# A change to a kernel

A Trainium2 kernel in raw Bass. Each change is traced through the code before it is run; then its result is given, and at the end why.

## The inputs

From the reference program:

~~~python
kernel_name = 'mk_macaron_d2_jaxref_r8_8a33c1'
~~~

The reference program's inputs, by name, type and shape:

~~~text
L0_attn_x: float32 [4, 512, 128]
L0_attn_in_proj_w: float32 [512, 128]
L0_attn_conv_w: float32 [256, 1, 4]
L0_attn_conv_b: float32 [256]
L0_attn_x_proj_w: float32 [33, 256]
L0_attn_dt_proj_w: float32 [256, 1]
L0_attn_dt_proj_b: float32 [256]
L0_attn_A_log: float32 [256, 16]
L0_attn_D: float32 [256]
L0_attn_out_proj_w: float32 [128, 256]
L0_ffn_w1_w: float32 [512, 128]
L0_ffn_w1_s: float32 [512]
L0_ffn_w2_w: float32 [512, 128]
L0_ffn_w2_s: float32 [512]
L0_ffn_h1_w: float32 [512, 512]
L0_ffn_h1_s: float32 [512]
L0_ffn_h2_w: float32 [512, 512]
L0_ffn_h2_s: float32 [512]
L0_ffn_w3_w: float32 [128, 512]
L0_ffn_w3_s: float32 [128]
L1_attn_Wq: float32 [128, 1024]
L1_attn_bq: float32 [1024]
L1_attn_Wkv: float32 [128, 256]
L1_attn_bkv: float32 [256]
L1_attn_Wo: float32 [1024, 128]
L1_ffn_gate_w: float32 [64, 128]
L1_ffn_gate_bias: float32 [64]
L1_ffn_Wg: float32 [64, 88, 128]
L1_ffn_Wu: float32 [64, 88, 128]
L1_ffn_Wd: float32 [64, 128, 88]
L1_ffn_Sg: float32 [176, 128]
L1_ffn_Su: float32 [176, 128]
L1_ffn_Sd: float32 [128, 176]
~~~

## The kernel

This version passes the check below. Parts that the changes do not touch are left out, as marked.

~~~python
from contextlib import ExitStack
import numpy as np
import concourse.bass as bass
from concourse import mybir
P = 128
T = 512
NB = 4
NT = T * NB
HID = 512
HC = HID // P
DS = 16
MC = 2
HEADS = 8
E, I = 64, 88
# ... lines 15 to 36 left out
def program(nc, d):
    ctx = ExitStack()
    with ctx:
        def keeper(stack):
            return lambda name, shape, dt=F32: stack.enter_context(nc.sbuf_tensor(name, shape, dt))
        def sem(name):
            return ctx.enter_context(nc.semaphore(name))
# ... lines 44 to 55 left out
        with ExitStack() as layer:
# ... lines 57 to 65 left out
            with ExitStack() as s:
                fb = keeper(s)
                m_raw = fb("m_raw", [P, 2 * T])
                dt_b = m_raw[:, :].rearrange("p (m t) -> p m t", m=MC)
# ... lines 70 to 74 left out
                xc = fb("xc", [P, MC, NT])
                sz = fb("sz", [P, MC, NT])
                dt = fb("dt", [P, MC, NT])
                du = fb("du", [P, MC, NT])
                g_hi = fb("g_hi", [P, MC, T], F32R)
                g_lo = fb("g_lo", [P, MC, T], F32R)
# ... lines 81 to 86 left out
        with ExitStack() as layer:
# ... lines 88 to 110 left out
            with ExitStack() as s:
                fb = keeper(s)
                xb_hi, xb_lo = fb("xb_hi", [P, T], F32R), fb("xb_lo", [P, T], F32R)
                k_hi, k_lo = fb("k_hi", [P, T], F32R), fb("k_lo", [P, T], F32R)
                v_hi, v_lo = fb("v_hi", [P, 4, P], F32R), fb("v_lo", [P, 4, P], F32R)
                kv32 = fb("kv32", [P, 2, T])
                q32 = fb("q32", [P, 2, T])
                q_hi, q_lo = fb("q_hi", [P, 2, T], F32R), fb("q_lo", [P, 2, T], F32R)
                p32 = fb("p32", [P, 4, T])
                pt_hi, pt_lo = fb("pt_hi", [P, 3, T], F32R), fb("pt_lo", [P, 3, T], F32R)
                o_hi, o_lo = fb("o_hi", [P, 2, T], F32R), fb("o_lo", [P, 2, T], F32R)
                st = fb("st", [P, 2, 4, 4])
                maskr, idr = fb("maskr", [P, P], F32R), fb("idr", [P, P], F32R)
        ps = ctx.enter_context(nc.psum_tensor("ps", [P, 8, T], F32))
        ident = const[:, K_ID:K_ID + P]
        loaded = sem("loaded")
        ffn_in = [sem(f"ffn_in{k}") for k in range(3)]
        ones_set = sem("ones_set")
        w_split = sem("w_split")
        w_hi_c = sem("w_hi_c")
        w_split_c = sem("w_split_c")
        stored = sem("stored")
        phase_end = sem("phase_end")
        a_in, a_hi, a_lo = sem("a_in"), sem("a_hi"), sem("a_lo")
        class Signals:
            def __init__(self, sems, base):
                self.sems, self.base = sems, base
            def __getitem__(self, name):
                return self.sems[name]
            def __call__(self, name, n):
# ... lines 141 to 147 stand in the diff
        F1, F2 = group("ffn", {"gate": 4 * NB, "up": 4 * NB, "silu": 4 * NB, "hidden": 4 * NB, "mid": 8 * NB, "gelu": 8 * NB,
                               "hid_hi": 12 * NB, "hid_lo": 12 * NB, "out": NB, "x_new": NB}, 2)
        E1, E2 = group("moe", {"raw_in0": 32 * PAIRS, "raw_in1": 32 * PAIRS, "small_in": 32, "small_hi": 2, "small_lo": 2,
# ... lines 151 to 163 stand in the diff
        def start_phase(eng, k):
            eng.wait_ge(phase_end, 4 * k)
        def cut(b):
            return slice(b * T, (b + 1) * T)
        def mm3(pe, out, w_hi, w_lo, x_hi, x_lo, start, stop):
            pe.matmul(out, w_hi, x_hi, start=start, stop=False, skip_group_check=True)
            pe.matmul(out, w_hi, x_lo, start=False, stop=False, skip_group_check=True)
            return pe.matmul(out, w_lo, x_hi, start=False, stop=stop, skip_group_check=True)
        def split_hi(act, hi, full):
            return act.activation(hi, full, ACT.Identity)
        def split_lo(eng, lo, full, hi):
            return eng.tensor_tensor(lo, full, hi.bitcast(F32), ALU.subtract)
        def ln_pe(pe, L):
            def mean(b):
                pe.matmul(ps[:, b, :], mean_w[:, :], x[:, cut(b)], start=True, stop=True).then_inc(L["mean"], 1)
            def var(b):
                pe.wait_ge(*L("squared", b + 1))
                pe.matmul(ps[:, 4 + b, :], mean_w[:, :], ln_t[:, cut(b)], start=True, stop=True).then_inc(L["var"], 1)
            mean(0)
            mean(1)
# ... lines 184 to 191 left out
        def ln_dve(dve, L):
# ... lines 193 to 195 left out
            def normalise(b):
                dve.wait_ge(*L("dev", b + 1))
                dve.reciprocal(ln_t[:, cut(b)], ln_t[:, cut(b)]).then_inc(L["inv"], 1)
                dve.wait_ge(*L("inv", b + 1))
# ... lines 200 to 233 left out
        def ffn_pe(pe, S, L):
            banks_free(pe, L)
            with pe.Fori(0, NB) as i:
                blk = bass.ds(i * T, T)
                pe.wait_ge(*L("xn_lo", i + 1))
                for o in range(HC):
# ... lines 240 to 242 left out
                    if o == 3:
                        pe.wait_ge(*S("x_new", i))
# ... lines 245 to 273 left out
                        act.activation(f_h[:, o, :], ps[:, bank + o, :], ACT.Gelu, scale=cols[:, c0 + o:c0 + o + 1]).then_inc(S["gelu"], 1)
        def ffn_dve(dve, S):
            def split(i, layer_, o):
                q = 4 * layer_ + o
                dve.tensor_copy(hid_hi[:, layer_, o, :], f_h[:, o, :]).then_inc(S["hid_hi"], 1)
                dve.wait_ge(*S("hid_hi", 12 * i + q + 1))
                split_lo(dve, hid_lo[:, layer_, o, :], f_h[:, o, :], hid_hi[:, layer_, o, :]).then_inc(S["hid_lo"], 1)
            with dve.Fori(0, NB) as i:
                blk = bass.ds(i * T, T)
                for o in range(HC):
                    dve.wait_ge(*S("up", 4 * i + o + 1))
                    dve.wait_ge(*S("silu", 4 * i + o + 1))
                    dve.scalar_tensor_tensor(f_h[:, o, :], ps[:, 4 + o, :], cols[:, C_W2 + o:C_W2 + o + 1], f_s[:, o, :],
                                             ALU.mult, ALU.mult).then_inc(S["hidden"], 1)
                    dve.wait_ge(*S("hidden", 4 * i + o + 1))
                    split(i, 0, o)
                for layer_ in (1, 2):
                    for o in range(HC):
                        dve.wait_ge(*S("gelu", 8 * i + 4 * (layer_ - 1) + o + 1))
                        split(i, layer_, o)
# ... lines 294 to 347 stand in the diff
        def mix_act(act):
# ... lines 349 to 367 stand in the diff
                    act.wait_ge(phase_end, 4)
                    act.activation(dt[:, m, blk], ps[:, 5, :], ACT.Identity, scale=cols[:, C_DTW + m:C_DTW + m + 1],
# ... lines 370 to 397 stand in the diff
            dve.tensor_copy(sel_bc[:, :, :], const[:, K_ID32:K_ID32 + 2 * DS].unsqueeze(2).broadcast_to([P, 2 * DS, P]))\
                .then_inc(M["sel_set"], 1)
# ... lines 400 to 466 stand in the diff
        def moe_pe(pe, S, L):
            pe.wait_ge(*S("small_lo", 1))
            banks_free(pe, L)
            for t in range(NTT):
                pe.wait_ge(*L("xn_lo", t // 4 + 1))
                tt = slice(t * P, (t + 1) * P)
                r = slice(S_R, S_R + E)
                out = ps[:, 6 + t // 8, (t % 8) * E:(t % 8 + 1) * E]
                pe.matmul(out, xn_hi[:, tt], sh[:, r], start=True, stop=False, skip_group_check=True)
                pe.matmul(out, xn_hi[:, tt], sl[:, r], start=False, stop=False, skip_group_check=True)
                last = pe.matmul(out, xn_lo[:, tt], sh[:, r], start=False, stop=True, skip_group_check=True)
                if t % 8 == 7:
                    last.then_inc(S["logits"], 1)
            pe.wait_ge(*S("small_lo", 2))
            def gate_up(t, gh, gl, uh, ul, b, rows_):
                pe.wait_ge(*S("silu", t))
                mm3(pe, ps[0:rows_, 4, :], gh, gl, xn_hi[:, cut(b)], xn_lo[:, cut(b)], True, True).then_inc(S["gate"], 1)
                pe.wait_ge(*S("gated", t))
                mm3(pe, ps[0:rows_, 5, :], uh, ul, xn_hi[:, cut(b)], xn_lo[:, cut(b)], True, True).then_inc(S["up"], 1)
            def down(t, dh, dl, b, start, stop, rows_):
# ... lines 487 to 496 left out
            def expert_gate_up(i, j):
                c, b = j // NB, j % NB
                t = PER * i + SHARED + j
                if b == 0:
                    pe.wait_ge(*S("w_lo", 4 * i + 2 * c + 1))
# ... lines 502 to 504 left out
            def expert_down(i, j, stop):
                c, b = j // NB, j % NB
                if b == 0:
                    pe.wait_ge(*S("w_lo", 4 * i + 2 * c + 2))
# ... lines 509 to 537 left out
        def moe_act_tiles(act, S):
# ... lines 539 to 542 left out
            def gate_up_high(i, c, read):
                act.wait_ge(*S(f"raw_in{c}", 32 * i + 32))
                act.wait_ge(*S("spread", read))
                act.activation(eh[:, c, 1:4, :], e_raw[:, c, 1:4, :], ACT.Identity).then_inc(S["w_hi"], 1)
            def down_high(i, c, read):
                act.wait_ge(*S("down", read))
                act.activation(eh[:, c, 0, :], e_raw[:, c, 0, :], ACT.Identity).then_inc(S["w_hi"], 1)
            def silu(t, buf, rows_):
                act.wait_ge(*S("gate", t + 1))
                if not (isinstance(t, int) and t < 4):
                    act.wait_ge(*S("gated", t - 3))
# ... lines 554 to 592 left out
        def moe_pool_tiles(pool, S):
            def gate_up_low(i, c):
                pool.wait_ge(*S("w_hi", 4 * i + 2 * c + 1))
                split_lo(pool, el[:, c, 1:3, :], e_raw[:, c, 1:3, :], eh[:, c, 1:3, :]).then_inc(S["w_lo"], 1)
            def down_low(i, c):
                pool.wait_ge(*S("w_hi", 4 * i + 2 * c + 2))
                split_lo(pool, el[:, c, 0, :], e_raw[:, c, 0, :], eh[:, c, 0, :]).then_inc(S["w_lo"], 1)
# ... lines 600 to 620 left out
        def moe_dve(dve, S):
# ... lines 622 to 648 left out
            one = [s_.unsqueeze(2) for s_ in small]
# ... lines 650 to 687 left out
            def gate(t, buf, rows_):
# ... lines 689 to 692 left out
                dve.tensor_tensor(e_p[0:rows_, buf % 2, :], e_s[0:rows_, buf, :], ps[0:rows_, 5, :], ALU.mult).then_inc(S["gated"], 1)
                dve.wait_ge(*S("gated", t + 1))
# ... lines 695 to 705 left out
            for b in range(NB):
                dve.wait_ge(*S("down", SHARED + PER * (PAIRS - 1) + NB + b + 1))
                dve.scalar_tensor_tensor(x[:, cut(b)], ps[:, b, :], 0.5, x[:, cut(b)], ALU.mult, ALU.add).then_inc(S["x_new"], 1)
        def moe_load_small(sp, S):
            sp.dma_start(s_raw[:, :], d["l1_small"]).then_inc(S["small_in"], 16)
            sp.dma_start(sd_raw[:, :, :], d["sd"]).then_inc(S["small_in"], 16)
        def moe_load(sp, S):
            def chunk(i, c):
                sp.dma_start(e_raw[:, c, 0:3, :], d["experts"][bass.ds(2 * i + c, 1)].rearrange("a p k n -> p (a k) n"))\
                    .then_inc(S[f"raw_in{c}"], 16)
                sp.dma_start(e_raw[:, c, 3, :], d["pick"][bass.ds(2 * i + c, 1)].rearrange("a p n -> p (a n)"))\
                    .then_inc(S[f"raw_in{c}"], 16)
            chunk(0, 0)
            chunk(0, 1)
            with sp.Fori(0, PAIRS - 1) as i:
                for c in range(2):
                    sp.wait_ge(*S("w_lo", 4 * i + 2 * c + 2))
                    chunk(i + 1, c)
        SCALE = float(P) ** -0.5
        S_AT = {0: (1, 384), 1: (2, 0), 2: (1, 0), 3: (0, 0)}
        PT_AT = {0: (3, 0), 1: (4, 0), 2: (2, 256), 3: (4, 384)}
        def scores_at(r):
            bank, lo = S_AT[r]
            return ps[:, bank, lo:lo + P * (r + 1)]
        S_BANKS = ((3,), (2, 0), (1,))
        PT_UNITS = ((3, 0, T), (4, 0, T), (2, 256, 256))
        PT_PART = {0: (0, 0), 1: (1, 0), 2: (2, 0), 3: (1, 384)}
        def pt_psum(unit):
            bank, lo, n = PT_UNITS[unit]
            return ps[:, bank, lo:lo + n]
        def pt_at(kb):
            bank, lo = PT_AT[kb]
# ... lines 738 to 752 stand in the diff
                        out = scores_at(r)
                        pe.matmul(out, q_hi[:, h % 2, q], k_hi[:, 0:n], start=True, stop=False, skip_group_check=True)
                        pe.matmul(out, q_hi[:, h % 2, q], k_lo[:, 0:n], start=False, stop=False, skip_group_check=True)
                        pe.matmul(out, q_lo[:, h % 2, q], k_hi[:, 0:n], start=False, stop=False, skip_group_check=True)
# ... lines 757 to 793 stand in the diff
                for t in range(4):
                    tt = slice(t * P, (t + 1) * P)
                    out = ps[:, 6, tt]
                    pe.matmul(out, xb_hi[:, tt], ah[:, w], start=True, stop=False, skip_group_check=True)
# ... lines 798 to 807 stand in the diff
                        q_proj(i, h + 1)
                    turn(i, h)
                    if h + 1 < HEADS:
                        score(i, h + 1)
                    if h:
                        out_proj(i, h - 1)
                    values(i, h)
                out_proj(i, HEADS - 1)
# ... lines 816 to 837 stand in the diff
                for h in range(HEADS):
                    if h:
                        o_high(h - 1)
# ... lines 841 to 848 stand in the diff
                o_high(HEADS - 1)
        def att_dve(dve, L):
            dve.tensor_copy(idr[:, :], ident).then_inc(A["mask"], 1)
            dve.tensor_copy(maskr[:, :], const[:, K_MASK:K_MASK + P]).then_inc(A["mask"], 1)
            pe_t = const[:, K_PE:K_PE + T]
# ... lines 854 to 880 stand in the diff
                maxima(0)
                for h in range(HEADS):
                    if h:
# ... lines 884 to 912 stand in the diff
        def _(sp):
            sp.dma_start(x[:, 0:T], d["x"][:, 0:T]).then_inc(loaded, 16)
            sp.dma_start(x[:, T:NT], d["x"][:, T:NT]).then_inc(loaded, 16)
            sp.dma_start(cols[:, :], d["cols"]).then_inc(loaded, 16)
            for k in range(3):
                w = slice(FFN_CUTS[k], FFN_CUTS[k + 1])
# ... lines 919 to 924 stand in the diff
            moe_load_small(sp, E1)
            sp.dma_start(a_raw[:, :], d["attn"]).then_inc(a_in, 16)
            moe_load(sp, E1)
            start_phase(sp, 5)
            moe_load_small(sp, E2)
            moe_load(sp, E2)
            start_phase(sp, 6)
            sp.dma_start(d["out"], x[:, :]).then_inc(stored, 16)
# ... lines 933 to 938 stand in the diff
            pe.wait_ge(w_split, 4)
            ffn_pe(pe, F1, LN[0])
            end_phase(pe)
            start_phase(pe, 1)
            ln_pe(pe, LN[1])
            mix_pe(pe, LN[1])
            end_phase(pe)
            start_phase(pe, 2)
            ln_pe(pe, LN[2])
            ffn_pe(pe, F2, LN[2])
            end_phase(pe)
            start_phase(pe, 3)
            ln_pe(pe, LN[3])
            moe_pe(pe, E1, LN[3])
            end_phase(pe)
            start_phase(pe, 4)
            ln_pe(pe, LN[4])
            att_pe(pe, LN[4])
            end_phase(pe)
            start_phase(pe, 5)
            ln_pe(pe, LN[5])
            moe_pe(pe, E2, LN[5])
# ... lines 961 to 966 stand in the diff
            act.wait_ge(ffn_in[2], 16)
            split_hi(act, wh[:, W_H2:NW], w_raw[:, W_H2:NW]).then_inc(w_hi_c, 1)
# ... lines 969 to 975 stand in the diff
            end_phase(act)
            start_phase(act, 2)
            ln_act(act, LN[2])
            ffn_act(act, F2)
            end_phase(act)
            start_phase(act, 3)
            moe_act(act, E1)
            ln_act(act, LN[3])
            act.wait_ge(a_in, 16)
            split_hi(act, ah[:, :], a_raw[:, :]).then_inc(a_hi, 1)
            moe_act_tiles(act, E1)
            end_phase(act)
            start_phase(act, 4)
            ln_act(act, LN[4])
            att_act(act)
            end_phase(act)
            start_phase(act, 5)
            moe_act(act, E2)
            ln_act(act, LN[5])
            moe_act_tiles(act, E2)
# ... lines 996 to 1001 stand in the diff
            dve.memset(cols[:, C_EPS:C_EPS + 1], EPS).then_inc(ones_set, 1)
            dve.wait_ge(ones_set, 3)
            for k in range(2):
                w = slice(FFN_CUTS[k], FFN_CUTS[k + 1])
                dve.wait_ge(ffn_in[k], 16)
                dve.tensor_copy(wh[:, w], w_raw[:, w]).then_inc(w_split, 1)
                dve.wait_ge(w_split, 2 * k + 1)
                split_lo(dve, wl[:, w], w_raw[:, w], wh[:, w]).then_inc(w_split, 1)
            ln_dve(dve, LN[0])
            ffn_dve(dve, F1)
            end_phase(dve)
            start_phase(dve, 1)
            ln_dve(dve, LN[1])
            mix_dve(dve)
            end_phase(dve)
            start_phase(dve, 2)
            ln_dve(dve, LN[2])
            ffn_dve(dve, F2)
            end_phase(dve)
            start_phase(dve, 3)
            ln_dve(dve, LN[3])
            moe_dve(dve, E1)
            end_phase(dve)
            start_phase(dve, 4)
            ln_dve(dve, LN[4])
            att_dve(dve, LN[4])
            end_phase(dve)
            start_phase(dve, 5)
            ln_dve(dve, LN[5])
            moe_dve(dve, E2)
# ... lines 1032 to 1045 stand in the diff
            end_phase(pool)
            start_phase(pool, 2)
            ln_pool(pool, LN[2])
            end_phase(pool)
            start_phase(pool, 3)
            moe_pool(pool, E1)
            ln_pool(pool, LN[3])
            pool.wait_ge(a_hi, 1)
            split_lo(pool, al[:, :], a_raw[:, :], ah[:, :]).then_inc(a_lo, 1)
            moe_pool_tiles(pool, E1)
            end_phase(pool)
            start_phase(pool, 4)
            ln_pool(pool, LN[4])
            att_pool(pool)
            end_phase(pool)
            start_phase(pool, 5)
            moe_pool(pool, E2)
            ln_pool(pool, LN[5])
            moe_pool_tiles(pool, E2)
            end_phase(pool)
def constants():
# ... lines 1067 to 1080 left out
def kernel(**a):
    import concourse.bacc as bacc
    from concourse.bass_utils import run_bass_kernel_spmd
    a = {k: np.asarray(v) for k, v in a.items()}
# ... lines 1085 to 1109 left out
    arrays = {f"in_{k}": np.ascontiguousarray(v) for k, v in arrays.items()}
    nc = bacc.Bacc("TRN2", target_bir_lowering=False, num_devices=1)
    d = {k[3:]: nc.dram_tensor(k, v.shape, F32, kind="ExternalInput").ap() for k, v in arrays.items()}
# ... lines 1113 to 1116 left out
~~~

## The check

Each version is built for the chip and then run in the instruction-level simulator with its race detector on. The run must end, and the outputs must be finite and agree with the reference within bounds. A version can fail by a data race, a semaphore race, a deadlock, NaN or inf, wrong values, a read of memory that it has not written, or a refusal by the build. The simulator fills memory that was never written with NaN and refuses most reads of bytes that still belong to an earlier tile.

## Change 1, to the kernel above

~~~diff
--- before.py
+++ after.py
@@ -141,7 +141,9 @@
                 return self.sems[name], self.base[name] + n
         def group(tag, counts, runs):
             sems = {n: sem(f"{tag}_{n}") for n in counts}
-            return [Signals(sems, {n: k * c for n, c in counts.items()}) for k in range(runs)]
+            primed.extend(sems.values())
+            return [Signals(sems, {n: 1 + k * c for n, c in counts.items()}) for k in range(runs)]
+        primed, primed_all = [], sem("primed_all")
         TILES = 2 * NB + CH * NB
         ROUTE_STEPS = 26
         LN = group("ln", dict.fromkeys("mean centred squared var dev inv normed xn_hi xn_lo".split(), NB), 6)
@@ -151,13 +153,13 @@
                                "logits": 2, "scores": 2, "route": ROUTE_STEPS, "routed": 2, "rw_t": 4, "rwt": 4,
                                "spread": CH * NB, "w_hi": 2 * CH, "w_lo": 2 * CH, "x_new": NB}
                        | dict.fromkeys("gate up silu gated weighted h_hi h_lo down".split(), TILES), 2)
-        M = {n: sem(f"mix_{n}") for n in (
+        M, = group("mix", dict.fromkeys((
             "raw_in w_hi w_lo dt_w sel_set inproj zproj biased conv xc sz xc_hi xc_lo bcdt "
             "bc_hi bc_lo v nabs e ln dt du b_spread c_spread da db h c_copy hc y_sum ylin "
-            "gated g_hi g_lo out x_new aexp bc_zero dt_b").split()}
-        A = {n: sem(f"att_{n}") for n in (
+            "gated g_hi g_lo out x_new aexp bc_zero dt_b").split(), 0), 1)
+        A, = group("att", dict.fromkeys((
             "mask xb_hi xb_lo kv k32 k_hi k_lo v32 v_hi v_lo qp q32 q_hi q_lo s "
-            "mx nmx p inv pn pt pt_hi pt_lo o o_hi o_lo y x_new").split()}
+            "mx nmx p inv pn pt pt_hi pt_lo o o_hi o_lo y x_new").split(), 0), 1)
         block = ctx.enter_context(nc.Block())
         def end_phase(eng):
             eng.drain().then_inc(phase_end, 1)
@@ -294,54 +296,54 @@
                 dve.wait_ge(*S("out", i + 1))
                 dve.scalar_tensor_tensor(x[:, blk], ps[:, 3, :], w3_half[:, :], x[:, blk], ALU.mult, ALU.add).then_inc(S["x_new"], 1)
         def mix_pe(pe, L):
-            pe.wait_ge(M["w_lo"], 1)
+            pe.wait_ge(*M("w_lo", 1))
             banks_free(pe, L)
             with pe.Fori(0, NB) as i:
                 blk = bass.ds(i * T, T)
                 pe.wait_ge(*L("xn_lo", i + 1))
-                pe.wait_ge(M["conv"], 6 * i)
-                pe.wait_ge(M["sz"], 2 * i)
+                pe.wait_ge(*M("conv", 6 * i))
+                pe.wait_ge(*M("sz", 2 * i))
                 for o in range(2 * MC):
                     w = slice(M_IN + o * P, M_IN + (o + 1) * P)
                     mm3(pe, ps[:, o, :], mh[:, w], ml[:, w], xn_hi[:, blk], xn_lo[:, blk], True, True)\
                         .then_inc(M["inproj"] if o < MC else M["zproj"], 1)
                 for m in range(MC):
-                    pe.wait_ge(M["xc_lo"], 2 * i + m + 1)
+                    pe.wait_ge(*M("xc_lo", 2 * i + m + 1))
                     if m == 0:
-                        pe.wait_ge(M["dt_w"], 2)
-                        pe.wait_ge(M["bc_lo"], i)
-                        pe.wait_ge(M["v"], 2 * i)
+                        pe.wait_ge(*M("dt_w", 2))
+                        pe.wait_ge(*M("bc_lo", i))
+                        pe.wait_ge(*M("v", 2 * i))
                     w = slice(M_X + 33 * m + 1, M_X + 33 * m + 33)
                     mm3(pe, ps[0:2 * DS, 4, :], mh[:, w], ml[:, w], g_hi[:, m, :], g_lo[:, m, :], m == 0, m == MC - 1)
                     last = mm3(pe, ps[:, 5, :], dtw_hi[:, m, :], dtw_lo[:, m, :], g_hi[:, m, :], g_lo[:, m, :], m == 0, m == MC - 1)
                 last.then_inc(M["bcdt"], 1)
-            pe.wait_ge(M["v"], 2 * NB)
-            pe.wait_ge(M["sel_set"], 1)
-            pe.wait_ge(M["conv"], 6 * NB)
-            pe.wait_ge(M["sz"], 2 * NB)
-            pe.wait_ge(M["bc_lo"], NB)
-            pe.wait_ge(M["bc_zero"], 1)
+            pe.wait_ge(*M("v", 2 * NB))
+            pe.wait_ge(*M("sel_set", 1))
+            pe.wait_ge(*M("conv", 6 * NB))
+            pe.wait_ge(*M("sz", 2 * NB))
+            pe.wait_ge(*M("bc_lo", NB))
+            pe.wait_ge(*M("bc_zero", 1))
             with pe.Fori(0, NB) as i:
                 blk = bass.ds(i * T, T)
                 def spread(n):
-                    pe.wait_ge(M["db"], 32 * i + (2 * n - 2 if n >= 2 else 0))
+                    pe.wait_ge(*M("db", 32 * i + (2 * n - 2 if n >= 2 else 0)))
                     pe.matmul(ps[:, n % 2, :], sel_bc[:, n, :], bc[:, blk], start=True, stop=True).then_inc(M["b_spread"], 1)
-                    pe.wait_ge(M["c_copy"], 16 * i + (n - 1 if n >= 2 else 0))
+                    pe.wait_ge(*M("c_copy", 16 * i + (n - 1 if n >= 2 else 0)))
                     pe.matmul(ps[:, 2 + n % 2, :], sel_bc[:, DS + n, :], bc[:, blk], start=True, stop=True).then_inc(M["c_spread"], 1)
                 spread(0)
                 spread(1)
-                pe.wait_ge(M["ylin"], 2 * i)
+                pe.wait_ge(*M("ylin", 2 * i))
                 for n in range(DS):
                     for m in range(MC):
                         q = 2 * n + m
-                        pe.wait_ge(M["hc"], 32 * i + q + 1)
+                        pe.wait_ge(*M("hc", 32 * i + q + 1))
                         pe.matmul(ps[:, 4 + m, :], ident, m_hc[:, q % 2, :], start=(n == 0), stop=(n == DS - 1),
                                   skip_group_check=True).then_inc(M["y_sum"], 1)
                     if n + 2 < DS:
                         spread(n + 2)
-                pe.wait_ge(M["x_new"], i)
+                pe.wait_ge(*M("x_new", i))
                 for m in range(MC):
-                    pe.wait_ge(M["g_lo"], 2 * i + m + 1)
+                    pe.wait_ge(*M("g_lo", 2 * i + m + 1))
                     w = slice(M_OUT + m * P, M_OUT + (m + 1) * P)
                     last = mm3(pe, ps[:, 6, :], mh[:, w], ml[:, w], g_hi[:, m, :], g_lo[:, m, :], m == 0, m == MC - 1)
                 last.then_inc(M["out"], 1)
@@ -349,19 +351,19 @@
             with act.Fori(0, NB) as i:
                 blk = bass.ds(i * T, T)
                 for m in range(MC):
-                    act.wait_ge(M["inproj"], 2 * i + m + 1)
-                    act.wait_ge(M["xc"], 2 * i)
+                    act.wait_ge(*M("inproj", 2 * i + m + 1))
+                    act.wait_ge(*M("xc", 2 * i))
                     act.activation(m_y[:, m, :], ps[:, m, :], ACT.Identity, scale=cols[:, C_CONV + 4 * m + 3:C_CONV + 4 * m + 4],
                                    bias=cols[:, C_CB + m:C_CB + m + 1]).then_inc(M["biased"], 1)
                 for m in range(MC):
-                    act.wait_ge(M["zproj"], 2 * i + m + 1)
+                    act.wait_ge(*M("zproj", 2 * i + m + 1))
                     act.wait_ge(phase_end, 4)
                     act.activation(sz[:, m, blk], ps[:, 2 + m, :], ACT.Silu).then_inc(M["sz"], 1)
                 for m in range(MC):
-                    act.wait_ge(M["conv"], 6 * i + 3 * m + 3)
+                    act.wait_ge(*M("conv", 6 * i + 3 * m + 3))
                     act.wait_ge(phase_end, 4)
                     act.activation(xc[:, m, blk], m_y[:, m, :], ACT.Silu).then_inc(M["xc"], 1)
-                act.wait_ge(M["bcdt"], i + 1)
+                act.wait_ge(*M("bcdt", i + 1))
                 act.wait_ge(phase_end, 4)
                 act.activation(bc[0:2 * DS, blk], ps[0:2 * DS, 4, :], ACT.Identity).then_inc(M["bc_hi"], 1)
                 for m in range(MC):
@@ -370,28 +372,28 @@
                                    bias=cols[:, C_DTB + m:C_DTB + m + 1]).then_inc(M["v"], 1)
             act.activation(neg_a[:, :], cols[:, C_ALOG:C_ALOG + MC * DS], ACT.Exp).then_inc(M["aexp"], 1)
             for b in range(NB):
-                act.wait_ge(M["nabs"], b + 1)
+                act.wait_ge(*M("nabs", b + 1))
                 act.activation(du[:, :, cut(b)], du[:, :, cut(b)], ACT.Exp).then_inc(M["e"], 1)
             for b in range(NB):
-                act.wait_ge(M["e"], b + 1)
+                act.wait_ge(*M("e", b + 1))
                 act.activation(du[:, :, cut(b)], du[:, :, cut(b)], ACT.Ln, bias=1.0).then_inc(M["ln"], 1)
-            act.wait_ge(M["aexp"], 2)
+            act.wait_ge(*M("aexp", 2))
             with act.Fori(0, NB) as i:
-                act.wait_ge(M["dt_b"], i + 1)
+                act.wait_ge(*M("dt_b", i + 1))
                 for n in range(DS):
-                    act.wait_ge(M["c_spread"], 16 * i + n + 1)
-                    act.wait_ge(M["hc"], 32 * i + (2 * n - 2 if n >= 2 else 0))
+                    act.wait_ge(*M("c_spread", 16 * i + n + 1))
+                    act.wait_ge(*M("hc", 32 * i + (2 * n - 2 if n >= 2 else 0)))
                     act.activation(m_c[:, n % 2, :], ps[:, 2 + n % 2, :], ACT.Identity).then_inc(M["c_copy"], 1)
                     for m in range(MC):
                         q = 2 * n + m
-                        act.wait_ge(M["h"], 32 * i + (q - 1 if q >= 2 else 0))
+                        act.wait_ge(*M("h", 32 * i + (q - 1 if q >= 2 else 0)))
                         act.activation(m_da[:, q % 2, :], dt_b[:, m, :], ACT.Exp,
                                        scale=neg_a[:, m * DS + n:m * DS + n + 1]).then_inc(M["da"], 1)
                 for m in range(MC):
-                    act.wait_ge(M["gated"], 2 * i + m + 1)
+                    act.wait_ge(*M("gated", 2 * i + m + 1))
                     split_hi(act, g_hi[:, m, :], m_y[:, m, :]).then_inc(M["g_hi"], 1)
         def mix_dve(dve):
-            dve.wait_ge(M["w_lo"], 1)
+            dve.wait_ge(*M("w_lo", 1))
             for half, (src, dst) in enumerate(((mh, dtw_hi), (ml, dtw_lo))):
                 v = src[:, M_X:M_X + 66].rearrange("p (m c) -> p m c", m=MC)[:, :, 0:1].bitcast(F32)
                 dve.tensor_copy(dst[:, :, :], v.broadcast_to([P, MC, P])).then_inc(M["dt_w"], 1)
@@ -400,67 +402,67 @@
             with dve.Fori(0, NB) as i:
                 blk = bass.ds(i * T, T)
                 for m in range(MC):
-                    dve.wait_ge(M["biased"], 2 * i + m + 1)
+                    dve.wait_ge(*M("biased", 2 * i + m + 1))
                     for s_, j in enumerate((2, 1, 0)):
                         back = 3 - j
-                        dve.wait_ge(M["conv"], 6 * i + 3 * m + s_)
+                        dve.wait_ge(*M("conv", 6 * i + 3 * m + s_))
                         dve.scalar_tensor_tensor(m_y[:, m, back:T], ps[:, m, 0:T - back], cols[:, C_CONV + 4 * m + j:C_CONV + 4 * m + j + 1],
                                                  m_y[:, m, back:T], ALU.mult, ALU.add).then_inc(M["conv"], 1)
                 for m in range(MC):
-                    dve.wait_ge(M["xc"], 2 * i + m + 1)
-                    dve.wait_ge(M["bcdt"], i)
+                    dve.wait_ge(*M("xc", 2 * i + m + 1))
+                    dve.wait_ge(*M("bcdt", i))
                     dve.tensor_copy(g_hi[:, m, :], xc[:, m, blk]).then_inc(M["xc_hi"], 1)
-                    dve.wait_ge(M["xc_hi"], 2 * i + m + 1)
+                    dve.wait_ge(*M("xc_hi", 2 * i + m + 1))
                     split_lo(dve, g_lo[:, m, :], xc[:, m, blk], g_hi[:, m, :]).then_inc(M["xc_lo"], 1)
-                dve.wait_ge(M["bc_hi"], i + 1)
+                dve.wait_ge(*M("bc_hi", i + 1))
                 split_lo(dve, bc[2 * DS:4 * DS, blk], ps[0:2 * DS, 4, :], bc[0:2 * DS, blk]).then_inc(M["bc_lo"], 1)
-            dve.wait_ge(M["v"], 2 * NB)
+            dve.wait_ge(*M("v", 2 * NB))
             for b in range(NB):
                 dve.scalar_tensor_tensor(du[:, :, cut(b)], dt[:, :, cut(b)], -1.0, dt[:, :, cut(b)], ALU.mult, ALU.min).then_inc(M["nabs"], 1)
-            dve.wait_ge(M["aexp"], 1)
+            dve.wait_ge(*M("aexp", 1))
             dve.tensor_scalar(neg_a[:, :], neg_a[:, :], -1.0, None, ALU.mult).then_inc(M["aexp"], 1)
             for b in range(NB):
-                dve.wait_ge(M["ln"], b + 1)
+                dve.wait_ge(*M("ln", b + 1))
                 dve.scalar_tensor_tensor(dt[:, :, cut(b)], dt[:, :, cut(b)], 0.0, du[:, :, cut(b)], ALU.max, ALU.add).then_inc(M["dt"], 1)
-                dve.wait_ge(M["dt"], b + 1)
+                dve.wait_ge(*M("dt", b + 1))
                 dve.tensor_tensor(du[:, :, cut(b)], dt[:, :, cut(b)], xc[:, :, cut(b)], ALU.mult).then_inc(M["du"], 1)
-            dve.wait_ge(M["du"], NB)
+            dve.wait_ge(*M("du", NB))
             with dve.Fori(0, NB) as i:
                 blk = bass.ds(i * T, T)
                 def input_term(q):
                     n, m = q // 2, q % 2
-                    dve.wait_ge(M["h"], 32 * i + max(q - 1, 0))
-                    dve.wait_ge(M["b_spread"], 16 * i + n + 1)
+                    dve.wait_ge(*M("h", 32 * i + max(q - 1, 0)))
+                    dve.wait_ge(*M("b_spread", 16 * i + n + 1))
                     dve.tensor_tensor(m_db[:, q % 2, :], du[:, m, blk], ps[:, n % 2, :], ALU.mult).then_inc(M["db"], 1)
                 dve.tensor_copy(dt_b, dt[:, :, blk]).then_inc(M["dt_b"], 1)
                 input_term(0)
                 for q in range(2 * DS):
                     if q + 1 < 2 * DS:
                         input_term(q + 1)
-                    dve.wait_ge(M["da"], 32 * i + q + 1)
-                    dve.wait_ge(M["db"], 32 * i + q + 1)
-                    dve.wait_ge(M["hc"], 32 * i + (q - 1 if q >= 2 else 0))
+                    dve.wait_ge(*M("da", 32 * i + q + 1))
+                    dve.wait_ge(*M("db", 32 * i + q + 1))
+                    dve.wait_ge(*M("hc", 32 * i + (q - 1 if q >= 2 else 0)))
                     dve.tensor_tensor_scan(m_h[:, q % 2, :], m_da[:, q % 2, :], m_db[:, q % 2, :], 0.0,
                                            ALU.mult, ALU.add).then_inc(M["h"], 1)
                 for m in range(MC):
-                    dve.wait_ge(M["y_sum"], 32 * i + 31 + m)
+                    dve.wait_ge(*M("y_sum", 32 * i + 31 + m))
                     dve.scalar_tensor_tensor(m_y[:, m, :], xc[:, m, blk], cols[:, C_D + m:C_D + m + 1], ps[:, 4 + m, :],
                                              ALU.mult, ALU.add).then_inc(M["ylin"], 1)
                 for m in range(MC):
-                    dve.wait_ge(M["ylin"], 2 * i + m + 1)
+                    dve.wait_ge(*M("ylin", 2 * i + m + 1))
                     dve.tensor_tensor(m_y[:, m, :], m_y[:, m, :], sz[:, m, blk], ALU.mult).then_inc(M["gated"], 1)
                 for m in range(MC):
-                    dve.wait_ge(M["g_hi"], 2 * i + m + 1)
+                    dve.wait_ge(*M("g_hi", 2 * i + m + 1))
                     split_lo(dve, g_lo[:, m, :], m_y[:, m, :], g_hi[:, m, :]).then_inc(M["g_lo"], 1)
-                dve.wait_ge(M["out"], i + 1)
+                dve.wait_ge(*M("out", i + 1))
                 dve.tensor_tensor(x[:, blk], x[:, blk], ps[:, 6, :], ALU.add).then_inc(M["x_new"], 1)
         def mix_pool(pool):
             with pool.Fori(0, NB) as i:
                 for q in range(2 * DS):
                     n = q // 2
-                    pool.wait_ge(M["h"], 32 * i + q + 1)
-                    pool.wait_ge(M["c_copy"], 16 * i + n + 1)
-                    pool.wait_ge(M["y_sum"], 32 * i + (q - 1 if q >= 2 else 0))
+                    pool.wait_ge(*M("h", 32 * i + q + 1))
+                    pool.wait_ge(*M("c_copy", 16 * i + n + 1))
+                    pool.wait_ge(*M("y_sum", 32 * i + (q - 1 if q >= 2 else 0)))
                     pool.tensor_tensor(m_hc[:, q % 2, :], m_h[:, q % 2, :], m_c[:, n % 2, :], ALU.mult).then_inc(M["hc"], 1)
         SHARED = 2 * NB
         PER = 2 * NB
@@ -738,15 +740,15 @@
             return ps[:, bank, lo:lo + T - P * kb]
         def att_pe(pe, L):
             def q_proj(i, h):
-                pe.wait_ge(A["q32"], 8 * i + h)
+                pe.wait_ge(*A("q32", 8 * i + h))
                 w = slice(A_Q + h * P, A_Q + (h + 1) * P)
                 mm3(pe, ps[:, 5, :], ah[:, w], al[:, w], xb_hi[:, :], xb_lo[:, :], True, True).then_inc(A["qp"], 1)
             def score(i, h):
-                pe.wait_ge(A["q_lo"], 8 * i + h + 1)
-                pe.wait_ge(A["p"], 4 * (8 * i + h))
+                pe.wait_ge(*A("q_lo", 8 * i + h + 1))
+                pe.wait_ge(*A("p", 4 * (8 * i + h)))
                 for bank, tiles in enumerate(S_BANKS):
                     if bank == 2:
-                        pe.wait_ge(A["pt_lo"], 3 * (8 * i + h))
+                        pe.wait_ge(*A("pt_lo", 3 * (8 * i + h)))
                     for r in tiles:
                         n = P * (r + 1)
                         q = slice(r * P, n)
@@ -757,37 +759,37 @@
                         last = pe.matmul(out[:, r * P:n], idr[:, :], maskr[:, :], start=False, stop=True, skip_group_check=True)
                     last.then_inc(A["s"], 1)
             def turn(i, h):
-                pe.wait_ge(A["pn"], 4 * (8 * i + h) + 4)
-                pe.wait_ge(A["pt_lo"], 3 * (8 * i + h))
+                pe.wait_ge(*A("pn", 4 * (8 * i + h) + 4))
+                pe.wait_ge(*A("pt_lo", 3 * (8 * i + h)))
                 for tiles in ((0,), (1, 3), (2,)):
                     for kb in tiles:
                         for r in range(kb, 4):
                             last = pe.transpose(pt_at(kb)[:, (r - kb) * P:(r - kb + 1) * P], p32[:, r, kb * P:(kb + 1) * P], ident)
                     last.then_inc(A["pt"], 1)
             def values(i, h):
-                pe.wait_ge(A["o_lo"], 8 * i + h)
+                pe.wait_ge(*A("o_lo", 8 * i + h))
                 for kb in range(4):
                     unit, lo = PT_PART[kb]
                     if kb < 3:
-                        pe.wait_ge(A["pt_lo"], 3 * (8 * i + h) + kb + 1)
+                        pe.wait_ge(*A("pt_lo", 3 * (8 * i + h) + kb + 1))
                     n = T - kb * P
                     last = mm3(pe, ps[:, 6, kb * P:T], v_hi[:, kb, :], v_lo[:, kb, :], pt_hi[:, unit, lo:lo + n],
                                pt_lo[:, unit, lo:lo + n], kb == 0, kb == 3)
                 last.then_inc(A["o"], 1)
             def out_proj(i, h):
-                pe.wait_ge(A["o_lo"], 8 * i + h + 1)
+                pe.wait_ge(*A("o_lo", 8 * i + h + 1))
                 if h == 0:
-                    pe.wait_ge(A["x_new"], i)
+                    pe.wait_ge(*A("x_new", i))
                 w = slice(A_O + h * P, A_O + (h + 1) * P)
                 mm3(pe, ps[:, 7, :], ah[:, w], al[:, w], o_hi[:, h % 2, :], o_lo[:, h % 2, :], h == 0, h == HEADS - 1)\
                     .then_inc(A["y"], 1)
-            pe.wait_ge(A["mask"], 2)
+            pe.wait_ge(*A("mask", 2))
             pe.wait_ge(a_lo, 1)
             banks_free(pe, L)
             with pe.Fori(0, NB) as i:
-                pe.wait_ge(A["xb_lo"], i + 1)
-                pe.wait_ge(A["q32"], 8 * i)
-                pe.wait_ge(A["o_lo"], 8 * i)
+                pe.wait_ge(*A("xb_lo", i + 1))
+                pe.wait_ge(*A("q32", 8 * i))
+                pe.wait_ge(*A("o_lo", 8 * i))
                 w = slice(A_K, A_K + P)
                 mm3(pe, ps[:, 5, :], ah[:, w], al[:, w], xb_hi[:, :], xb_lo[:, :], True, True).then_inc(A["kv"], 1)
                 w = slice(A_V, A_V + P)
@@ -798,10 +800,10 @@
                     pe.matmul(out, xb_hi[:, tt], al[:, w], start=False, stop=False, skip_group_check=True)
                     last = pe.matmul(out, xb_lo[:, tt], ah[:, w], start=False, stop=True, skip_group_check=True)
                 last.then_inc(A["kv"], 1)
-                pe.wait_ge(A["k32"], i + 1)
+                pe.wait_ge(*A("k32", i + 1))
                 q_proj(i, 0)
-                pe.wait_ge(A["k_lo"], i + 1)
-                pe.wait_ge(A["v_lo"], i + 1)
+                pe.wait_ge(*A("k_lo", i + 1))
+                pe.wait_ge(*A("v_lo", i + 1))
                 score(i, 0)
                 for h in range(HEADS):
                     if h + 1 < HEADS:
@@ -816,22 +818,22 @@
         def att_act(act):
             with act.Fori(0, NB) as i:
                 def q_high(h):
-                    act.wait_ge(A["q32"], 8 * i + h + 1)
-                    act.wait_ge(A["s"], 3 * (8 * i + (h - 1 if h >= 2 else 0)))
+                    act.wait_ge(*A("q32", 8 * i + h + 1))
+                    act.wait_ge(*A("s", 3 * (8 * i + (h - 1 if h >= 2 else 0))))
                     split_hi(act, q_hi[:, h % 2, :], q32[:, h % 2, :]).then_inc(A["q_hi"], 1)
                 def probs(h):
-                    act.wait_ge(A["nmx"], 8 * i + h + 1)
-                    act.wait_ge(A["pt"], 3 * (8 * i + h))
+                    act.wait_ge(*A("nmx", 8 * i + h + 1))
+                    act.wait_ge(*A("pt", 3 * (8 * i + h)))
                     for r in (3, 2, 0, 1):
                         act.activation(p32[:, r, 0:P * (r + 1)], scores_at(r), ACT.Exp, scale=SCALE, bias=st[:, h % 2, 1, r:r + 1],
                                        accum_out=st[:, h % 2, 2, r:r + 1]).then_inc(A["p"], 1)
                 def o_high(h):
-                    act.wait_ge(A["o"], 8 * i + h + 1)
-                    act.wait_ge(A["y"], 8 * i + (h - 1 if h >= 2 else 0))
+                    act.wait_ge(*A("o", 8 * i + h + 1))
+                    act.wait_ge(*A("y", 8 * i + (h - 1 if h >= 2 else 0)))
                     act.activation(o_hi[:, h % 2, :], ps[:, 6, :], ACT.Identity).then_inc(A["o_hi"], 1)
-                act.wait_ge(A["k32"], i + 1)
+                act.wait_ge(*A("k32", i + 1))
                 split_hi(act, k_hi[:, :], kv32[:, 0, :]).then_inc(A["k_hi"], 1)
-                act.wait_ge(A["v32"], i + 1)
+                act.wait_ge(*A("v32", i + 1))
                 act.activation(v_hi[:, :, :].rearrange("p t n -> p (t n)"), kv32[:, 1, :], ACT.Identity).then_inc(A["v_hi"], 1)
                 q_high(0)
                 probs(0)
@@ -841,8 +843,8 @@
                     if h + 1 < HEADS:
                         q_high(h + 1)
                     for unit, (_, _, n) in enumerate(PT_UNITS):
-                        act.wait_ge(A["pt"], 3 * (8 * i + h) + unit + 1)
-                        act.wait_ge(A["o"], 8 * i + h)
+                        act.wait_ge(*A("pt", 3 * (8 * i + h) + unit + 1))
+                        act.wait_ge(*A("o", 8 * i + h))
                         act.activation(pt_hi[:, unit, 0:n], pt_psum(unit), ACT.Identity).then_inc(A["pt_hi"], 1)
                     if h + 1 < HEADS:
                         probs(h + 1)
@@ -854,27 +856,27 @@
             with dve.Fori(0, NB) as i:
                 blk = bass.ds(i * T, T)
                 def q_full(h):
-                    dve.wait_ge(A["qp"], 8 * i + h + 1)
-                    dve.wait_ge(A["q_lo"], 8 * i + (h - 1 if h >= 2 else 0))
+                    dve.wait_ge(*A("qp", 8 * i + h + 1))
+                    dve.wait_ge(*A("q_lo", 8 * i + (h - 1 if h >= 2 else 0)))
                     dve.scalar_tensor_tensor(q32[:, h % 2, :], ps[:, 5, :], cols[:, C_BQ + h:C_BQ + h + 1], pe_t,
                                              ALU.add, ALU.add).then_inc(A["q32"], 1)
                 def maxima(h):
                     for r in (3, 2, 0, 1):
-                        dve.wait_ge(A["s"], 3 * (8 * i + h) + {3: 1, 2: 2, 0: 2, 1: 3}[r])
+                        dve.wait_ge(*A("s", 3 * (8 * i + h) + {3: 1, 2: 2, 0: 2, 1: 3}[r]))
                         dve.tensor_reduce(st[:, h % 2, 0, r:r + 1], scores_at(r), AX, ALU.max).then_inc(A["mx"], 1)
-                    dve.wait_ge(A["mx"], 4 * (8 * i + h) + 4)
+                    dve.wait_ge(*A("mx", 4 * (8 * i + h) + 4))
                     dve.tensor_scalar(st[:, h % 2, 1, :], st[:, h % 2, 0, :], -SCALE, None, ALU.mult).then_inc(A["nmx"], 1)
                 def o_low(h):
-                    dve.wait_ge(A["o_hi"], 8 * i + h + 1)
+                    dve.wait_ge(*A("o_hi", 8 * i + h + 1))
                     split_lo(dve, o_lo[:, h % 2, :], ps[:, 6, :], o_hi[:, h % 2, :]).then_inc(A["o_lo"], 1)
                 dve.wait_ge(*L("xn_lo", NB))
-                dve.wait_ge(A["qp"], 8 * i)
+                dve.wait_ge(*A("qp", 8 * i))
                 dve.tensor_copy(xb_hi[:, :], xn_hi[:, blk].bitcast(F32)).then_inc(A["xb_hi"], 1)
-                dve.wait_ge(A["xb_hi"], i + 1)
+                dve.wait_ge(*A("xb_hi", i + 1))
                 dve.tensor_copy(xb_lo[:, :], xn_lo[:, blk].bitcast(F32)).then_inc(A["xb_lo"], 1)
-                dve.wait_ge(A["kv"], 2 * i + 1)
+                dve.wait_ge(*A("kv", 2 * i + 1))
                 dve.scalar_tensor_tensor(kv32[:, 0, :], ps[:, 5, :], cols[:, C_BK:C_BK + 1], pe_t, ALU.add, ALU.add).then_inc(A["k32"], 1)
-                dve.wait_ge(A["kv"], 2 * i + 2)
+                dve.wait_ge(*A("kv", 2 * i + 2))
                 dve.tensor_tensor(kv32[:, 1, :].rearrange("p (t n) -> p t n", t=4), ps[:, 6, :].rearrange("p (t n) -> p t n", t=4),
                                   rows[:, R_BV:R_BV + P].unsqueeze(1).broadcast_to([P, 4, P]), ALU.add).then_inc(A["v32"], 1)
                 q_full(0)
@@ -884,29 +886,29 @@
                         o_low(h - 1)
                     if h + 1 < HEADS:
                         q_full(h + 1)
-                    dve.wait_ge(A["p"], 4 * (8 * i + h) + 4)
+                    dve.wait_ge(*A("p", 4 * (8 * i + h) + 4))
                     dve.reciprocal(st[:, h % 2, 3, :], st[:, h % 2, 2, :]).then_inc(A["inv"], 1)
-                    dve.wait_ge(A["inv"], 8 * i + h + 1)
+                    dve.wait_ge(*A("inv", 8 * i + h + 1))
                     for r in range(4):
                         n = P * (r + 1)
                         dve.tensor_scalar(p32[:, r, 0:n], p32[:, r, 0:n], st[:, h % 2, 3, r:r + 1], None, ALU.mult).then_inc(A["pn"], 1)
                     for unit, (_, _, n) in enumerate(PT_UNITS):
-                        dve.wait_ge(A["pt_hi"], 3 * (8 * i + h) + unit + 1)
+                        dve.wait_ge(*A("pt_hi", 3 * (8 * i + h) + unit + 1))
                         split_lo(dve, pt_lo[:, unit, 0:n], pt_psum(unit), pt_hi[:, unit, 0:n]).then_inc(A["pt_lo"], 1)
                     if h + 1 < HEADS:
                         maxima(h + 1)
                 o_low(HEADS - 1)
-                dve.wait_ge(A["y"], 8 * i + 8)
+                dve.wait_ge(*A("y", 8 * i + 8))
                 dve.tensor_tensor(x[:, blk], x[:, blk], ps[:, 7, :], ALU.add).then_inc(A["x_new"], 1)
         def att_pool(pool):
             with pool.Fori(0, NB) as i:
-                pool.wait_ge(A["k_hi"], i + 1)
+                pool.wait_ge(*A("k_hi", i + 1))
                 split_lo(pool, k_lo[:, :], kv32[:, 0, :], k_hi[:, :]).then_inc(A["k_lo"], 1)
-                pool.wait_ge(A["v_hi"], i + 1)
+                pool.wait_ge(*A("v_hi", i + 1))
                 split_lo(pool, v_lo[:, :, :].rearrange("p t n -> p (t n)"), kv32[:, 1, :],
                          v_hi[:, :, :].rearrange("p t n -> p (t n)")).then_inc(A["v_lo"], 1)
                 for h in range(HEADS):
-                    pool.wait_ge(A["q_hi"], 8 * i + h + 1)
+                    pool.wait_ge(*A("q_hi", 8 * i + h + 1))
                     split_lo(pool, q_lo[:, h % 2, :], q32[:, h % 2, :], q_hi[:, h % 2, :]).then_inc(A["q_lo"], 1)
         FFN_CUTS = (W_G, W_H1, W_H2, NW)
         @block.sync
@@ -919,6 +921,7 @@
                 sp.dma_start(w_raw[:, w], d["ffn"][:, w]).then_inc(ffn_in[k], 16)
             sp.dma_start(const[:, :], d["const"]).then_inc(loaded, 16)
             sp.dma_start(rows[:, :], d["rows"]).then_inc(loaded, 16)
+            sp.wait_ge(primed_all, 1)
             start_phase(sp, 1)
             sp.dma_start(m_raw[:, 0:NM], d["mixer"]).then_inc(M["raw_in"], 16)
             start_phase(sp, 3)
@@ -933,6 +936,7 @@
             sp.wait_ge(stored, 16)
         @block.tensor
         def _(pe):
+            pe.wait_ge(primed_all, 1)
             pe.wait_ge(ones_set, 1)
             pe.wait_ge(loaded, 80)
             ln_pe(pe, LN[0])
@@ -961,6 +965,7 @@
             end_phase(pe)
         @block.scalar
         def _(act):
+            act.wait_ge(primed_all, 1)
             act.wait_ge(loaded, 80)
             act.wait_ge(ones_set, 3)
             ln_act(act, LN[0])
@@ -969,7 +974,7 @@
             ffn_act(act, F1)
             end_phase(act)
             start_phase(act, 1)
-            act.wait_ge(M["raw_in"], 16)
+            act.wait_ge(*M("raw_in", 16))
             split_hi(act, mh[:, :], m_raw[:, 0:NM]).then_inc(M["w_hi"], 1)
             ln_act(act, LN[1])
             mix_act(act)
@@ -996,6 +1001,7 @@
             end_phase(act)
         @block.vector
         def _(dve):
+            dve.wait_ge(primed_all, 1)
             dve.memset(mean_w[:, :], 1.0 / P).then_inc(ones_set, 1)
             dve.wait_ge(loaded, 80)
             dve.tensor_scalar(w3_half[:, :], cols[:, C_W3:C_W3 + 1], 0.5, None, ALU.mult).then_inc(ones_set, 1)
@@ -1032,14 +1038,17 @@
             end_phase(dve)
         @block.gpsimd
         def _(pool):
+            for signal in primed:
+                pool.sem_inc(signal, 1)
+            pool.sem_inc(primed_all, 1)
             ln_pool(pool, LN[0])
             pool.wait_ge(w_hi_c, 1)
             split_lo(pool, wl[:, W_H2:NW], w_raw[:, W_H2:NW], wh[:, W_H2:NW]).then_inc(w_split_c, 1)
             end_phase(pool)
             start_phase(pool, 1)
             pool.memset(bc[4 * DS:P, :].bitcast(F32), 0.0).then_inc(M["bc_zero"], 1)
-            pool.wait_ge(M["bc_zero"], 1)
-            pool.wait_ge(M["w_hi"], 1)
+            pool.wait_ge(*M("bc_zero", 1))
+            pool.wait_ge(*M("w_hi", 1))
             split_lo(pool, ml[:, :], m_raw[:, 0:NM], mh[:, :]).then_inc(M["w_lo"], 1)
             ln_pool(pool, LN[1])
             mix_pool(pool)
~~~

### Trace

1. The hunks, in order.
- `group`: each semaphore goes into `primed`, and every base becomes `1 + k * c`. `primed` and a new semaphore `primed_all` are made.
- `M` and `A`: plain dicts become one-run `Signals` with counts 0, so their base is 1.
- `mix_pe`, `mix_act`, `mix_dve`, `mix_pool`: each `wait_ge(M["x"], n)` becomes `wait_ge(*M("x", n))`.
- `att_pe`, `att_act`, `att_dve`, `att_pool`: the same for `A`.
- `sync`: `sp.wait_ge(primed_all, 1)` after the first loads.
- `tensor`, `scalar`, `vector`: the same wait as first instruction. `scalar` also has `M("raw_in", 16)`.
- `gpsimd`: a loop of `pool.sem_inc(signal, 1)`, then `pool.sem_inc(primed_all, 1)`. Two M waits are rewritten.
No buffer, bank, shape or operand changes.

2. Python names. `group` reads `primed`, which is bound on the line after the `def` and before `LN = group(...)`. The closure finds it at call time. `primed.extend(sems.values())` runs once per group, not once per run, so F1/F2 share one prime, as do E1/E2 and the six LN runs. `M, = group(..., 1)` unpacks a list of one. `M["inproj"]` goes through `__getitem__` and gives the semaphore for `then_inc`. `M("v", n)` gives the pair (semaphore, 1 + n). The parentheses in `dict.fromkeys(("..." ).split(), 0), 1)` balance.

3. Semaphore number. Mix has 14 + 17 + 8 = 39 names, att 15 + 13 = 28, ln 9, ffn 10, and moe has 15 + 8 = 23. That makes 109. The printed singles are loaded, three ffn_in, ones_set, w_split, w_hi_c, w_split_c, stored, phase_end, a_in, a_hi, a_lo and now primed_all, 14. The sum is 123. The Trainium skill's overview gives 256 semaphores per core, of which some are reserved, so one more likely fits.

4. Is any wait off by one? Each final value is the old one plus 1, and each threshold the old one plus 1. Examples:
- Mixer trip i = 0: `M("conv", 0)` waits for 1, met by the prime. PE issues inproj; two increments take it 1 -> 3. ACT waits `M("inproj", 1)` = 2, then 3.
- Trip i = 2: `M("conv", 12)` = 13, and two trips of six increments over 1 give 13.
- Trip i = 3: `M("hc", 32*3 + 31 + 1)` = 129, and Pool's 128 increments over 1 give 129.
- att trip i = 3, h = 7: `A("p", 4*31 + 4)` = 129, equal to 1 + 128. `A("y", 32)` = 33, equal to 1 + 32.
- `aexp`: ACT gives 2, DVE waits `M("aexp", 1)` = 2 and gives 3, ACT waits 3. Right.
- `mask`: two copies give 3, PE waits `A("mask", 2)` = 3.
Counts agree.

5. An unconverted M or A wait would be let through one increment early. In the printed text every `wait_ge` on M or A appears in a changed form, including `M("raw_in", 16)`, `M("bc_zero", 1)`, `M("w_hi", 1)` and `M("w_lo", 1)`. `loaded`, `ones_set`, `w_split`, `a_lo`, `phase_end` are not in a group and stay unprimed. The left-out lines of `ln_act`, `banks_free` and `moe_dve` cannot be read. What is printed of the LN, FFN and MoE helpers waits through `L(...)` or `S(...)`, whose base already differed from 0 in later runs.

6. Second-run bases. F2 uses base 1 + c. For `gate` c = 16, F1 ends at 17, and F2's first `S("gate", 1)` is 18. LN[k] for name mean is 1 + 4k: LN[5] waits from 22 to 25, and 24 increments over 1 give 25. E1's `raw_in0` ends at 1 + 32 * PAIRS, E2's base. Consistent.

7. Can an increment of a primed semaphore, or a wait on one, come before the prime? PE, ACT and DVE have `wait_ge(primed_all, 1)` first. Pool runs its `sem_inc`s first on its own stream. SP issues its loads before the wait, but those increment `loaded` and `ffn_in`, which are unprimed; the first group semaphore on SP is `M["raw_in"]`, after `wait_ge(primed_all, 1)`. Pool's `primed_all` increment follows the others on the same sequencer. The danger with sequencer increments in the PSUM page is about signalling completion of an engine instruction; here no engine instruction precedes the loop, and only semaphore values are signalled. So the order prime -> `primed_all` -> everything else holds.

8. Deadlock by the new gate? Pool's loop waits for nothing, so `primed_all` reaches 1. Pool's following `ln_pool` needs LN increments from the other engines, which are released by then. SP's new wait stands after all loads that phase 0 needs. No cycle.

9. Could the prime let a wait pass early? A wait for 1 + 0 is meant to be free. A wait for 1 + n needs the prime and n real increments. Data ordering is therefore exactly that of the old n. For `A("pt_lo", 3*(8*i + h))` at i = 0, h = 0 the threshold is 1, free as before; at h = 1 it is 4, after three splits.

10. DMA semaphores. `M["raw_in"]`, `raw_in0`, `raw_in1` and `small_in` now hold 1 when a DMA first posts to them, and the waits are for 17, 33 and so on. The Trainium skill's DMA page says a DMA semaphore should be dedicated, be 0 at first DMA use, and be waited on in multiples of 16. This version departs from that. By arithmetic it is safe: 1 + 15 = 16 is below 17, so only the full sixteen engine increments pass `M("raw_in", 16)`. For `raw_in0` at i = 0, two DMAs must give 32 to reach 33, so neither can be missing. The next chunk is issued only after `S("w_lo", 4*i + 2*c + 2)`, so no later DMA fills in. Each DMA's own increment stays 16, which is the other half of the rule. Whether a builder check or the detector rejects a compute increment of 1 on such a semaphore is not shown by any printed line; this remains open.

11. Expressions. `1 + 6 * i` with a loop register uses the same int-plus-expression form as `self.base[name] + n` already did for F2 and LN. A register loop now meets M and A values of the same kind. The largest, around 1 + 2 * 32 * PAIRS on `raw_in0`, is one above the old one.

12. Weighing. Thresholds and increments shift together, the gate orders the primes ahead of all uses, and no memory access changes. The riskiest item is the DMA semaphore that starts at 1; its wait of 17 is still met only by the whole transfer. `sp.wait_ge(primed_all, 1)` before `start_phase(sp, 1)` closes the race with the prime. The forecast is a pass, with a refusal over the mixed DMA semaphore as the remaining risk.

Verdict before the run: it passes the check (chance of passing: 70 in 100).

### Result

The version passed the check.

## Why change 1 passed

A near version failed with a semaphore race:

~~~text
SemaphoreRace: DVE (I-3935) waits for semaphore $113 ln_mean >= 2, which can be met by Pool (I-5722) (incremented it to 1), PE (I-166) (incremented it to 2) and also by PE (I-166) (incremented it to 2), PE (I-167) (incremented it to 3), PE (I-168) (incremented it to 4): on hardware the wait may pass after either.
~~~

From that version to this one:

~~~diff
--- before.py
+++ after.py
@@ -144,5 +144,5 @@
             primed.extend(sems.values())
             return [Signals(sems, {n: 1 + k * c for n, c in counts.items()}) for k in range(runs)]
-        primed = []
+        primed, primed_all = [], sem("primed_all")
         TILES = 2 * NB + CH * NB
         ROUTE_STEPS = 26
@@ -922,4 +922,5 @@
             sp.dma_start(const[:, :], d["const"]).then_inc(loaded, 16)
             sp.dma_start(rows[:, :], d["rows"]).then_inc(loaded, 16)
+            sp.wait_ge(primed_all, 1)
             start_phase(sp, 1)
             sp.dma_start(m_raw[:, 0:NM], d["mixer"]).then_inc(M["raw_in"], 16)
@@ -936,4 +937,5 @@
         @block.tensor
         def _(pe):
+            pe.wait_ge(primed_all, 1)
             pe.wait_ge(ones_set, 1)
             pe.wait_ge(loaded, 80)
@@ -964,4 +966,5 @@
         @block.scalar
         def _(act):
+            act.wait_ge(primed_all, 1)
             act.wait_ge(loaded, 80)
             act.wait_ge(ones_set, 3)
@@ -999,4 +1002,5 @@
         @block.vector
         def _(dve):
+            dve.wait_ge(primed_all, 1)
             dve.memset(mean_w[:, :], 1.0 / P).then_inc(ones_set, 1)
             dve.wait_ge(loaded, 80)
@@ -1037,4 +1041,5 @@
             for signal in primed:
                 pool.sem_inc(signal, 1)
+            pool.sem_inc(primed_all, 1)
             ln_pool(pool, LN[0])
             pool.wait_ge(w_hi_c, 1)
~~~

Priming adds 1 to every group semaphore and to every base, so each threshold and each final count move together. It breaks most easily if a real increment can land before Pool's prime.

The near version had no gate. Its message says DVE's wait `ln_mean >= 2` could be met by Pool (I-5722) then PE (I-166), or by PE alone (I-166, I-167, I-168). The value 2 did not identify one set of increments; the message supplies that rule.

Here Pool issues `pool.sem_inc(primed_all, 1)` after the loop over `primed`. PE, ACT and DVE each open with `wait_ge(primed_all, 1)`. PE therefore cannot raise `ln_mean` until it holds 1, and the first increment to reach 2 is PE's first mean.

SP's own wait is the least critical. `start_phase(sp, 1)` already needs `phase_end` at 4, which includes Pool's `end_phase`, after the primes. Dropping it alone was not run.

One doubt stays for the chip: the DMA page says a DMA semaphore must be 0 at first DMA use and be waited on in multiples of 16. `raw_in` starts at 1 and is waited on at 17. The simulator accepted it; no chip run shows it.

The trace in hindsight. The forecast was right. Step 7 decided it: Pool primes first, and the other compute engines wait on `primed_all` before touching a group semaphore. The near version's message confirms that this order is what matters.

Step 12 is false where it says the SP wait "closes the race with the prime". SP's group increments already stood behind `phase_end` at 4, and the race reported was closed by the gate on PE, whose increments of `ln_mean` now follow the prime.

The counts in steps 3, 4 and 6 recount correctly: 109 grouped plus 14 single semaphores is 123. The result settles step 10's doubt about a build or detector refusal, but not the DMA page's rule on the chip. Step 5 rested partly on left-out lines of `ln_act`, `banks_free` and `moe_dve`.

To carry over. When a semaphore is given a nonzero starting value by one engine's increment, check that each increment a wait does not count is ordered after that wait or after the increments it counts, the prime included, not only that the thresholds were shifted. Check DMA semaphores separately, since the DMA page asks for 0 at first use.
